# A change to a kernel

A Trainium2 kernel in raw Bass. Each change is traced through the code before it is run; then its result is given, and at the end why.

## The inputs

From the reference program:

~~~python
kernel_name = 'mk_gnn_preln_d1_gnn_r8_d11a39'
_drawn_inputs = setup_inputs
def setup_inputs(seed: int=0):
    np.random.seed(seed)
    _w = jnp.asarray
    def _rec_inputs():
        import jax
        import jax.numpy as jnp
        _gk = jax.random.key(seed)
        x = -0.0005121 + 1.001 * jax.random.normal(jax.random.fold_in(_gk, 1), (6250, 64), jnp.float32)
        src = jax.random.randint(jax.random.fold_in(_gk, 2), (200000,), 0, 6250, jnp.int32)
        dst = jax.random.randint(jax.random.fold_in(_gk, 3), (200000,), 0, 6250, jnp.int32)
        _o = jnp.argsort(dst, stable=True)
        src = src[_o]
        dst = dst[_o]
        edge_type_16 = jax.random.randint(jax.random.fold_in(_gk, 12), (200000,), 0, 16, jnp.int32)
        return (x, src, dst, edge_type_16)
    x, src, dst, edge_type_16 = _rec_inputs()
    def _L0_gnn_setup():
        import jax, jax.numpy as jnp
        import numpy as np
        N_NODES = 6250
        N_EDGES = 100000
        D_IN = 64
        D_OUT = 64
        NUM_RELS = 16
        key = jax.random.key(seed)
        k1, k2, k3, k4, k5 = jax.random.split(key, 5)
        feat = jax.random.normal(k1, (N_NODES, D_IN), dtype=jnp.float32)
        weight = jax.random.normal(k2, (NUM_RELS, D_IN, D_OUT), dtype=jnp.float32) * 0.05
        src = jax.random.randint(k3, (N_EDGES,), 0, N_NODES, dtype=jnp.int32)
        dst = jax.random.randint(k4, (N_EDGES,), 0, N_NODES, dtype=jnp.int32)
        etypes = jax.random.randint(k5, (N_EDGES,), 0, NUM_RELS, dtype=jnp.int32)
        return {'feat': feat, 'weight': weight, 'src': src, 'dst': dst, 'etypes': etypes}
    _L0_gnn_all = _L0_gnn_setup()
    _L0_gnn_in = {k: v for k, v in _L0_gnn_all.items() if k in ('weight',)}
    del _L0_gnn_all
    return {'x': x, 'src': src, 'dst': dst, 'edge_type_16': edge_type_16, 'L0_gnn_weight': _L0_gnn_in['weight']}
def setup_inputs(seed=0):
    import zlib
    import numpy as np
    out = dict(_drawn_inputs(seed))
    spreads = {}
    factors = {}
    for name, (base, spread) in spreads.items():
        noise = np.random.default_rng([zlib.crc32(name.encode()), seed]).standard_normal(out[name].shape)
        drawn = base * np.exp(spread * noise) if base else spread * noise
        out[name] = jnp.asarray(drawn.astype(out[name].dtype))
    for name, factor in factors.items():
        out[name] = (out[name] * factor).astype(out[name].dtype)
    return out
~~~

## The kernel

This version passes the check below. Parts that the changes do not touch are left out, as marked.

~~~python
import itertools
from contextlib import ExitStack
import numpy as np
import concourse.bass as bass
import concourse.mybir as mybir
F32 = mybir.dt.float32
F16 = mybir.dt.float16
BF16 = mybir.dt.bfloat16
I32 = mybir.dt.int32
ALU = mybir.AluOpType
ACT = mybir.ActivationFunctionType
AX = mybir.AxisListType.X
P = 128
EPS = 1e-5
BANK = 512
# ... lines 16 to 19 left out
def gnn_program(nc, x, src, dst, etype, weight, out):
    N, D = x.shape
    E = src.shape[0]
    R = weight.shape[0]
    NT = -(-N // P)
    NLAST = N - (NT - 1) * P
    ROW = 3 * D
    RD = R * D
    assert 2 * D == P and RD == 2 * BANK
    NS, SJ, SQ, SK, SW, GR = 140, 7, 17, 3, 32, 4
    CAP = P // 2
    XC = P // GR
    assert XC == SW
    NPR, PT = NS // 2, 2 * SJ
    NSA = P
    NSB = NS - NSA
    NGR = NS // GR
    KR, HCH, GB, MB = 22, ((0, 9), (9, SQ)), -(-SQ // 2), 9
    HPART, HRING = max(high - low for low, high in HCH), 3
    SEDGE = SJ * P
    KEYS = R * SW
    S_END = NS * SEDGE
    PJ, PW, PRING, PHOTS = 6, 32, 8, 6
    PEDGE = PJ * P
    NP = -(-(E - S_END) // PEDGE)
    PREST = E - S_END - (NP - 1) * PEDGE
    PFIRST = (PEDGE - PREST) // P
    PSKIP = PEDGE - PREST - PFIRST * P
    tiles_of = lambda m: range(PFIRST if m == NP - 1 else 0, PJ)
    rows_of = lambda m, j: slice(PSKIP if m == NP - 1 and j == PFIRST else 0, P)
    BCR = 2
    PAIRS = -(-NT // 2)
    TRING = 3
    NFULL = N // NT
    NODD = N - NFULL * NT
    EVEN, PEVEN = NFULL // 16 * 16, (NP - 1) // 16 * 16
    assert NS % GR == 0 and SQ * SK >= NT and NP <= P and NSA < NS and 3 * SEDGE <= NT * D and NFULL == P - 1 and PSKIP in (0, 32, 64, 96)
    ROUND = 1.5 * 2.0 ** 23
    T_PIECES = 1 + 5 * (PAIRS - 1) + 2 * (NT - 2 * (PAIRS - 1))
    PIECES = T_PIECES + 4
    CHUNKS = ((0, 3), (3, 6), (6, GB))
    STREAM = [(n, c) for n in range(NPR) for c in range(len(CHUNKS))]
    weigh_at = 1
    sum_at = (0, 0, 1, 2)
    def sort_pair(n, c, ahead, at):
        return n + ahead if n + ahead < NPR and c == at else None
    permuted = lambda n, c: sort_pair(n, c, 2, 0)
    turned = lambda n, c: sort_pair(n, c, 2, 1)
    spilled = lambda n, c: sort_pair(n, c, 2, 2)
    ranked = lambda n, c: sort_pair(n, c, 3, 2)
    def banks_of(n, c):
        return range(*CHUNKS[c])
    def ranges_of(n, c):
        a, b = CHUNKS[c]
        return range(2 * a, min(2 * b, SQ))
    def turns(k):
        if k == 0:
            return 0
        return (k - 1) // 5 + 1 if k < T_PIECES and (k - 1) % 5 == 0 and (k - 1) // 5 + 1 < PAIRS else None
    def product(k):
        i = (k - 1) // 5
        return i, k - 1 - 5 * i - (i + 1 < PAIRS)
    turned_by = lambda i: 0 if i == 0 else 1 + 5 * (i - 1)
    def piece_bank(k):
        return k - T_PIECES if k >= T_PIECES else 4 + turns(k) % 2 if turns(k) is not None else product(k)[1]
    def piece_before(k):
        return max((j for j in range(k) if piece_bank(j) == piece_bank(k)), default=-1)
    ET = -(-E // P)
    EREM = E - (ET - 1) * P
    EB = -(-ET // P)
    GST = 8
    GS = ET // GST
    GTAIL = ET - GS * GST
    EBFULL = E // (P * P)
    RESTQ = E // P - EBFULL * P
    gbanks = tuple((b, min(b + 4, EB)) for b in range(0, EB, 4))
# ... lines 96 to 144 stand in the diff
    added_by = lambda k: sum(adds_of(i) for i in range(k + 1))
    def target_bank(k):
        return ps[(7, 5)[k % 2]]
    def sum_place(m):
        at = GR * SW + batches[batch[m]].index(m) * PW
        return slice(at, at + PW)
    assert GR == 4 and GR * SW + max(len(ms) for ms in batches) * PW <= BANK and max(len(ms) for ms in sums_in) <= len(sum_at)
    assert 128 + 2 * SJ * NSB <= 448
    ROW_AT, RANGE_AT, SOURCE_AT, TURN_AT, KEY_LOAD_AT, WINDOW_AT, KEY_AT, KEY_TURN_AT, RELATION_AT = 6, 7, 8, 12, 16, 20, 21, 26, 30
    def gather_bank(u):
        return u % 3
    def gather_before(u):
        return max((v for v in range(max(0, u - 3), u) if gather_bank(v) == gather_bank(u)), default=-1)
    table = nc.dram_tensor("table", [NT * P * R, D], F32).ap()
    rel_dram = nc.dram_tensor("rel_dram", [NPR * SQ, P], F16).ap()
    ctx = ExitStack()
    sb = lambda name, shape, dt=F32: ctx.enter_context(nc.sbuf_tensor(name, shape, dt))
    sem = lambda name: ctx.enter_context(nc.semaphore(name))
    with ctx:
        x_sb = sb("x_sb", [P, NT, D])
        h_sb = sb("h_sb", [P, NT, D])
        res = h_sb
        late = h_sb[:, :, :].rearrange("p t d -> p (t d)")
        late_a, late_b, late_c = (late[0:NSB, i * SEDGE:(i + 1) * SEDGE] for i in range(3))
        parts = sb("parts", [P, NT, ROW], BF16)
        w_cat = sb("w_cat", [P, R, D])
        ident = sb("ident", [P, P])
        hT = sb("hT", [P, 2, P])
        row_idx = sb("row_idx", [P, PJ, NP], I32)
        key_p = sb("key_p", [P, PJ, NP])
        vals = sb("vals", [P, NS, SJ, 4], F16)
        ranges = sb("ranges", [P, PT, SQ], F16)
        ranks = sb("ranks", [P, PT, SQ])
        rank = sb("rank", [P, PT])
        spill_mask = sb("spill_mask", [P, PT], F16)
        spill_rank = sb("spill_rank", [P, NPR, PT])
        spill_hot = sb("spill_hot", [P, SJ, 2 * XC], F16)
        spill_z = sb("spill_z", [P, 2, 8])
        spill_coef = sb("spill_coef", [P, 2, 8])
        spill_terms = sb("spill_terms", [P, 2, 8])
        spill_sum = sb("spill_sum", [P, 2])
        spill_row = sb("spill_row", [P, 2], I32)
        msg_x = sb("msg_x", [P, 2, D])
        win_x = sb("win_x", [P, 2, GR * SW])
        iota_own = sb("iota_own", [P, GR * SW])
        spreadv = sb("spreadv", [P, PT, 2, SQ], F16)
        z_sb = sb("z_sb", [P, 3, 2, SQ])
        rel_row = sb("rel_row", [SQ, 2, P], F16)
        iota_key = sb("iota_key", [P, R * SW], F16)
        iota_slot = sb("iota_slot", [P, P], F16)
        iota_range = sb("iota_range", [P, SQ], F16)
        iota_win = sb("iota_win", [P, PW])
        node_id = sb("node_id", [P, SK])
        tri = sb("tri", [P, P], F16)
        ones = sb("ones", [P, P], F16)
        min_s, max_s, min_p, max_p = (sb(n, [P, 1]) for n in ("min_s", "max_s", "min_p", "max_p"))
        base_s, base_p = sb("base_s", [P, 1], I32), sb("base_p", [P, 1], I32)
        base_row = sb("base_row", [1, NS + NP], I32)
        excess = sb("excess", [P, 4])
        min_b, max_b = sb("min_b", [P, 1]), sb("max_b", [P, 1])
        base_b = sb("base_b", [P, 1], I32)
        excess_max = sb("excess_max", [P, 1])
        flag = sb("flag", [1, 1])
        flag_int = sb("flag_int", [1, 1], I32)
        accT = sb("accT", [P, NT * P + PW])
        centred = accT[:, 0:NT * D].rearrange("p (t d) -> p t d", d=D)
        squares = accT[:, NT * D:2 * NT * D].rearrange("p (t d) -> p t d", d=D)
        HOTC = HRING * SK * HPART * P // 2
        KHOTC = KR * R * SW // 2
        u1 = sb("u1", [P, HOTC + KHOTC])
        hot = u1[:, 0:HOTC].bitcast(BF16).rearrange("p (b k c) -> p b k c", b=HRING, k=SK)
        khot = u1[:, HOTC:HOTC + KHOTC].bitcast(BF16).rearrange("p (b c) -> p b c", b=KR)
        nat = {}
        at = 0
        for name, width in (("src_s", SEDGE), ("typ_s", SEDGE), ("dst_s", SEDGE), ("row_s", SEDGE), ("rel_s", SEDGE),
                            ("qid_s", SEDGE)):
            nat[name] = u1[:, at:at + width]
            at += width
        assert at <= HOTC + KHOTC
        stat_sum, stat_mean, stat_sq, stat_var, stat_std, stat_rstd = (
            u1[:, at + i * NT:at + (i + 1) * NT] for i in range(6))
        assert at + 6 * NT <= HOTC + KHOTC
        for name in ("src_p", "typ_p", "dst_p"):
            nat[name] = sb(name, [P, PEDGE])[:, :]
        g_nat = {name: u1[:, i * EB * P:(i + 1) * EB * P] for i, name in enumerate(("src", "typ", "dst", "row", "dstf"))}
        U2 = BCR * SQ * P // 2 + MB * ROW + GR * KEYS + PT * CAP // 2
# ... lines 231 to 238 left out
        slot_hot = u2[:, a0:a0 + PT * CAP // 2].bitcast(F16).rearrange("p (j z) -> p j z", j=SJ)
        u3 = sb("u3", [P, TRING * 2 * RD])
        t_out = u3[:, :].rearrange("p (k t c) -> p k t c", k=TRING, t=2)
        msg_p = u3[:, 0:PRING * PJ * D].rearrange("p (b j d) -> p b j d", b=PRING, j=PJ)
        hot_p = u3[:, PRING * PJ * D:(PRING + PHOTS * PW // D) * PJ * D].rearrange("p (b j w) -> p b j w", b=PHOTS, j=PJ)
# ... lines 244 to 248 left out
        ps = [ctx.enter_context(nc.psum_tensor(f"ps{i}", [P, BANK], F32)) for i in range(8)]
        CH = ((0, 16), (16, 32), (32, NT))
        chunk_of = lambda t: next(c for c, (a, b) in enumerate(CH) if a <= t < b)
# ... lines 252 to 263 left out
        s_ranges, s_ranked, s_slots, s_vals, s_z, s_zev, s_relT, s_relrow = (
            sem(f"s_{n}") for n in ("ranges", "ranked", "slots", "vals", "z", "zev", "relT", "relrow"))
# ... lines 266 to 272 left out
        s_hotp, s_sump, s_go = sem("s_hotp"), sem("s_sump"), sem("s_go")
# ... lines 274 to 283 left out
        fetched = lambda m: sum(len(tiles_of(k)) for k in range(m % PRING, m + 1, PRING))
# ... lines 285 to 294 left out
        def store_out(eng, which):
            n = 0
            for g, (a, b) in enumerate(out_groups):
# ... lines 298 to 312 left out
        def _(sp):
# ... lines 314 to 345 left out
            sp.dma_start(base_row[:, NS:].rearrange("o (s u) -> o s u", u=1), base_p[0:NP, :]).then_inc(s_row_p, 16)
            for g in range(2, NPR):
# ... lines 348 to 373 left out
        def _(pool):
# ... lines 375 to 379 left out
            pool.memset(tri[:, :], 1.0).then_inc(s_const, 1)
            pool.wait_ge(s_const, 2)
            pool.affine_select(out=tri[:, :], in_=tri[:, :], compare_op=ALU.is_gt, fill=0.0, base=0,
                               pattern=[[1, P]], channel_multiplier=-1).then_inc(s_const, 1)
            for tile, pattern, base, per in ((iota_range, [[1, SQ]], 0, 0), (iota_slot, [[1, P]], 0, 0),
                                             (iota_win, [[1, PW]], 0, 0), (node_id, [[P, SK]], 0, 1),
                                             (iota_key, [[1, R * SW]], 1, 0)):
# ... lines 387 to 411 left out
            def wait_for_sign():
                begun[0] += 1
                pool.wait_ge(s_go, begun[0])
            def fetch_spilled():
                w = spilled_fetch[begun[0]]
# ... lines 417 to 425 left out
            for m in range(NP):
# ... lines 427 to 429 left out
                for j in tiles_of(m):
                    while spilled_fetch[begun[0]] is not None:
# ... lines 432 to 437 left out
            while begun[0] < FETCHES:
# ... lines 439 to 458 left out
        def _(act):
# ... lines 460 to 462 left out
            for arr, name, s in ((src, "src_p", s_src_p), (etype, "typ_p", s_typ_p), (dst, "dst_p", s_dst_p)):
                there = arr[S_END:S_END + (NP - 1) * PEDGE].rearrange("(s f) -> s f", s=NP - 1)
                for low, high in ((0, PEVEN), (PEVEN, NP - 1)):
                    act.dma_start(nat[name][low:high, :].bitcast(I32), there[low:high, :]).then_inc(s, 16)
                act.dma_start(nat[name][NP - 1:NP, :].bitcast(I32), arr[E - PEDGE:E].rearrange("(s f) -> s f", s=1)).then_inc(s, 16)
# ... lines 468 to 474 left out
            def take_turned(n):
                which, a, b = n // 2, n % 2 * 4, (4, SJ)[n % 2]
                act.wait_ge(s_turn_s, n + 1)
                seen = ps[6 + n % 2][:, 0:(b - a) * NSA].rearrange("p (j s) -> p s j", s=NSA)
                to = vals[:, 0:NSA, a:b, (0, 1, 3)[which]]
                act.copy(to, seen).then_inc(s_turned_s, 1)
            def take_piece(k):
                act.wait_ge(s_tpc, k + 1)
                if k >= T_PIECES:
                    r = k - T_PIECES
                    there, a, b = (row_idx, key_p)[r // 2], r % 2 * (PJ // 2), (PJ // 2, PJ)[r % 2]
                    act.copy(there[:, a:b, :], ps[piece_bank(k)][:, 0:(b - a) * NP].rearrange("p (j s) -> p j s", s=NP)).then_inc(s_tev, 1)
                elif turns(k) is not None:
                    i = turns(k)
                    act.copy(hT[0:D * blocks_of(i), i % 2, :], ps[piece_bank(k)][0:D * blocks_of(i), 0:P]).then_inc(s_tev, 1)
                else:
# ... lines 491 to 494 left out
                    half, t = j // n, j % n
                    act.copy(t_out[:, i % TRING, t, half * BANK:(half + 1) * BANK], ps[piece_bank(k)][:, :]).then_inc(s_tev, 1)
                    if j == 2 * n - 1:
                        act.wait_ge(s_tev, k + 1)
                        rows = table[:, :].rearrange("(t p r) d -> p t (r d)", t=NT, r=R)[:, 2 * i:2 * i + n, :]
                        act.dma_start(rows, t_out[:, i % TRING, 0:n, :]).then_inc(s_tw[i % TRING], 16)
            def take_z(g):
# ... lines 502 to 505 left out
                for a in range(2):
                    rows = slice(a * CAP, (a + 1) * CAP)
                    act.copy(z_sb[rows, g % 3, :, :].rearrange("p v q -> p (v q)"),
                             ps[6][rows, a * 2 * SQ:(a + 1) * 2 * SQ]).then_inc(s_zev, 1)
            def take_rel(g):
# ... lines 511 to 513 left out
                act.copy(rel_row[:, g % 2, :], ps[6][0:SQ, 0:P]).then_inc(s_relrow, 1)
            def take_spilled(g):
# ... lines 516 to 519 left out
                act.copy(spill_z[:, w % 2, :], ps[6][:, 480:488]).then_inc(s_xzev, 1)
            def take_last(part):
                act.wait_ge(s_turn_b, part + 1)
                for i, v in (((0, 0), (1, 1)), ((0, 3),))[part]:
                    seen = ps[6][:, 128 + i * SJ * NSB:128 + (i + 1) * SJ * NSB].rearrange("p (j s) -> p s j", s=NSB)
# ... lines 525 to 549 left out
            def take_messages(n, c):
                for b in banks_of(n, c):
# ... lines 552 to 557 left out
                    act.copy(msg_s[:, u % MB, 0:width, :].rearrange("p q c -> p (q c)"),
                             ps[gather_bank(u)][:, 0:width * ROW]).then_inc(s_gev, 1)
            def take_sums(n):
# ... lines 561 to 564 left out
                for a in range(2):
                    act.copy(agg[:, n % 2 * 2 + a, :], ps[3 + a][:, :]).then_inc(s_aev, 1)
            for n, c in STREAM:
                take_messages(n, c)
                if turned(n, c):
                    take_rel(turned(n, c))
                if spilled(n, c) and spilled(n, c) % 2 == 1:
                    take_spilled(spilled(n, c))
# ... lines 573 to 576 left out
                if permuted(n, c):
                    take_z(permuted(n, c))
            take_sums(NPR - 1)
            def general(act):
                for n, (a, b) in enumerate(gbanks):
                    act.wait_ge(s_gT, n + 1)
                    act.copy(g_row[:, a * P:b * P], ps[n % 4][:, 0:(b - a) * P])
                    act.copy(g_key[:, a * P:b * P], ps[4 + n % 4][:, 0:(b - a) * P]).then_inc(s_gE, 1)
# ... lines 585 to 587 left out
        def _(dve):
            steps = [0]
            def step(ins):
                steps[0] += 1
                ins.then_inc(s_ix, 1)
# ... lines 593 to 595 left out
            def ln_step(ins):
                lns[0] += 1
                ins.then_inc(s_ln, 1)
# ... lines 599 to 630 left out
            step(dve.tensor_scalar(qid_s, rel_s, (SK - 1) / 2, 1.0 / SK, ALU.subtract, ALU.mult))
# ... lines 632 to 634 left out
            step(dve.scalar_tensor_tensor(rel_s, qid_s, float(-SK), rel_s, ALU.mult, ALU.add))
# ... lines 636 to 645 left out
            def gathered_indices():
                src_p, typ_p, dst_p = (nat[n][0:NP, :] for n in ("src_p", "typ_p", "dst_p"))
                dve.wait_ge(s_dst_p, 48)
                dve.tensor_reduce(min_p[0:NP, :], dst_p.bitcast(I32), AX, ALU.min)
                step(dve.tensor_reduce(max_p[0:NP, :], dst_p.bitcast(I32), AX, ALU.max))
                dve.tensor_scalar(base_p[0:NP, :], min_p[0:NP, :], 0.0, float(N), ALU.max, ALU.min).then_inc(s_base_p, 1)
                dve.scalar_tensor_tensor(excess[0:NP, 1:2], max_p[0:NP, :], float(1 - PW), min_p[0:NP, :], ALU.add, ALU.subtract)
                dve.wait_ge(s_src_p, 48)
                dve.wait_ge(s_typ_p, 48)
                step(dve.scalar_tensor_tensor(typ_p, src_p.bitcast(I32), float(P * R), typ_p.bitcast(I32), ALU.mult, ALU.add))
                step(dve.tensor_scalar(src_p, src_p.bitcast(I32), float(NT // 2), 1.0 / NT, ALU.subtract, ALU.mult))
                step(dve.tensor_scalar(src_p, src_p, ROUND, ROUND, ALU.add, ALU.subtract))
                dve.scalar_tensor_tensor(typ_p, src_p, float(R - NT * P * R), typ_p, ALU.mult, ALU.add)
                step(dve.tensor_scalar(dst_p, dst_p.bitcast(I32), min_p[0:NP, :], None, ALU.subtract))
                dve.nop(nofuse=True).then_inc(s_nat_p, 1)
            def sort_ranges(g):
# ... lines 662 to 667 left out
                qids = vals[:, 2 * g:2 * g + 2, :, 0:1].rearrange("p s j v -> p (s j) v").to_broadcast([P, PT, SQ])
                dve.tensor_tensor(ranges[:, :, :], qids, repeat(iota_range[:, :], PT), ALU.is_equal).then_inc(s_ranges, 1)
            def placed(hots, first, ranks, n):
                there = hots[:, :, :].rearrange("p j (a z) -> p a j z", a=2)
                places = iota_slot[:, first:first + n].rearrange("p (a j z) -> p a j z", a=1, j=1).to_broadcast([P, 2, SJ, n])
                mine = ranks.rearrange("p (a j z) -> p a j z", j=SJ, z=1).to_broadcast([P, 2, SJ, n])
                return dve.tensor_tensor(there, places, mine, ALU.is_equal)
            def sort_slots(g):
                dve.wait_ge(s_ranked, g + 1)
                dve.wait_ge(s_ranges, g + 1)
                step(dve.tensor_tensor(ranks[:, :, :], ps[6][:, 0:PT * SQ].rearrange("p (c q) -> p c q", q=SQ), ranges[:, :, :],
# ... lines 679 to 684 left out
                dve.tensor_scalar(spill_mask[:, :], rank[:, :], float(CAP), None, ALU.is_ge).then_inc(s_mask, 1)
            def sort_spilled(g):
# ... lines 687 to 689 left out
                step(dve.scalar_tensor_tensor(spill_rank[:, g, :], ps[6][:, 448:448 + PT], 1.0, spill_mask[:, :], ALU.add, ALU.mult))
# ... lines 691 to 705 left out
            def sort_values(g):
# ... lines 707 to 710 left out
                each = ranges[:, :, :].rearrange("p c (o q) -> p c o q", o=1).to_broadcast([P, PT, 2, SQ])
                mine = vals[:, 2 * g:2 * g + 2, :, 1::2].rearrange("p s j (v o) -> p (s j) v o", o=1)
                dve.tensor_tensor(spreadv[:, :, :, :], each, mine.to_broadcast([P, PT, 2, SQ]), ALU.mult).then_inc(s_vals, 1)
# ... lines 714 to 717 left out
            def last_supers(n):
# ... lines 719 to 723 left out
                if n == RANGE_AT:
                    step(dve.tensor_scalar(late_c, late_a, (SK - 1) / 2, 1.0 / SK, ALU.subtract, ALU.mult))
                    step(dve.tensor_scalar(late_c, late_c, ROUND, ROUND, ALU.add, ALU.subtract))
                if n == SOURCE_AT:
                    step(dve.scalar_tensor_tensor(late_a, late_c, float(-SK), late_a, ALU.mult, ALU.add))
# ... lines 729 to 755 left out
            for a in range(GR):
                own = slice(a * XC, (a + 1) * XC)
                for i, v, coef in ((0, 0, SK * P * R), (0, 1, R), (0, 2, 1), (1, 2, -SW), (1, 3, 1)):
                    dve.memset(spill_coef[own, i, a % 2 * 4 + v:a % 2 * 4 + v + 1], float(coef))
            step(dve.memset(iota_own[:, :], -1000.0))
            for i in range(GR):
                own = slice(i * XC, (i + 1) * XC)
                last = dve.tensor_copy(iota_own[own, own], iota_win[own, :])
            step(last)
# ... lines 765 to 773 left out
            def source_hots(n, c):
                b, part, (low, high) = n % BCR, len(HCH) * n + c, HCH[c]
                dve.wait_ge(s_bc[b], 16 * (n // BCR + 1))
                if part >= HRING:
                    last_n, last_c = divmod(part - HRING, len(HCH))
                    dve.wait_ge(s_gat, GB * last_n + -(-HCH[last_c][1] // 2))
                for k in range(SK):
                    there = min(high, (NT - k + SK - 1) // SK)
                    last = dve.tensor_scalar(hot[:, part % HRING, k, 0:(there - low) * P], bc[:, b, low * P:there * P],
                                             node_id[:, k:k + 1], None, ALU.is_equal)
                last.then_inc(s_hot, 1)
# ... lines 785 to 791 left out
            def gathered_hots(m):
# ... lines 793 to 798 left out
                dve.tensor_tensor(hot_p[:, m % PHOTS, :, :], repeat(iota_win[:, :], PJ), spread(key_p[:, :, m], PW),
                                  ALU.is_equal).then_inc(s_hotp, 1)
            def add_sums(k):
                bank = target_bank(k)
                def add(rows, base, width, at):
# ... lines 804 to 806 left out
                    dve.tensor_tensor(here, here, bank[rows, at], ALU.add).then_inc(s_add, 1)
# ... lines 808 to 813 left out
                _, bases = nc.values_load_multi_w_load_instructions(
# ... lines 815 to 819 left out
                for i, base in enumerate(bases):
                    add(slice(0, P), base, SW, slice(i * SW, (i + 1) * SW))
                if batches[k]:
                    if batches[k][0] == 0:
                        dve.wait_ge(s_row_p, 16)
                    _, bases = nc.values_load_multi_w_load_instructions(
                        base_row[0:1, NS + batches[k][0]:NS + batches[k][-1] + 1], engines=[dve.engine], min_val=0, max_val=N,
                        skip_runtime_bounds_check_because="the bases are clamped to it where they are made")
                    for m, base in zip(batches[k], bases):
                        add(slice(0 if len(tiles_of(m)) > 1 else tiles_of(m)[0] % 2 * D, P), base, PW, sum_place(m))
# ... lines 830 to 840 left out
            for n in range(NPR):
                ahead, sorting = n + 1 < NPR, n + 2 < NPR
                if sorting:
                    sort_slots(n + 2)
                    sort_values(n + 2)
                    if n + 3 < NPR:
# ... lines 847 to 857 left out
                for m in sums_in[n + 1] if ahead else ():
# ... lines 859 to 861 left out
                if n % 2 == 1 and n + 2 < NPR:
# ... lines 863 to 866 left out
                if n == NPR - 3:
# ... lines 868 to 870 left out
                if n == NPR - 2:
                    dve.wait_ge(s_excessT, 1)
                    step(dve.tensor_reduce(flag[:, :], ps[6][0:1, 0:P], AX, ALU.max))
                    dve.tensor_scalar(flag_int[:, :], flag[:, :], 0.0, None, ALU.max).then_inc(s_flag, 1)
            def last_sums(dve):
                before_last = added[0]
                add_sums(NPR // 2 - 1)
                add_sums(NPR // 2)
                all_added, added[0] = added[0], before_last
                return all_added
            def general(dve):
# ... lines 882 to 885 left out
                step(dve.scalar_tensor_tensor(g_nat["row"], g_nat["src"].bitcast(I32), float(P * R), g_nat["typ"].bitcast(I32),
# ... lines 887 to 889 left out
                step(dve.scalar_tensor_tensor(g_nat["row"], g_nat["src"], float(R - NT * P * R), g_nat["row"], ALU.mult, ALU.add))
                dve.tensor_copy(g_nat["dstf"], g_nat["dst"].bitcast(I32)).then_inc(s_gprep, 1)
                dve.wait_ge(s_gE, len(gbanks))
                with dve.Fori(0, GS + 1) as s:
                    dve.tensor_copy(g_idx[:, :], g_row[:, bass.ts(s, GST)]).then_inc(s_gix, 1)
                    for w in range(NT):
                        u = s * NT + w
                        step_key = spread(g_key[:, bass.ts(s, GST)], P)
                        dve.scalar_tensor_tensor(g_hot[:, :, :], step_key, float(-w * P), repeat(iota_slot[:, :], GST),
                                                 ALU.add, ALU.is_equal).then_inc(s_goh, 1)
                        dve.wait_ge(s_gmm, u + 1)
                        here = accT[0:D, w * P:(w + 1) * P]
                        dve.tensor_tensor(here, here, ps[0][0:D, 0:P], ALU.add).then_inc(s_gadd, 1)
                        dve.wait_ge(s_gadd, u + 1)
            general_if_over(dve, general, last_sums)
            dve.memset(excess_max[:, :], 0.0).then_inc(s_done, 1)
            for g, (a, b) in enumerate(out_groups):
                dve.wait_ge(s_oT, g + 1)
                for half in range(2):
                    for i in range(a, b, OB // 2):
                        n = min(b - i, OB // 2)
                        bank = ps[g % 4 * 2 + (i - a) // (OB // 2)][:, 0:n * P].rearrange("p (t h d) -> p t h d", h=2, d=D)
                        other = (x_sb, res)[half][:, i:i + n, :]
                        if half:
                            dve.wait_ge(s_half, 2 * g + 1 + (i > a))
                        last = dve.tensor_tensor(res[:, i:i + n, :], bank[:, :, half, :], other, ALU.add)
                        if half == 0:
                            last.then_inc(s_half, 1)
                last.then_inc(s_res, 1)
        @block.tensor
        def _(pe):
            pe.wait_ge(s_id, 2)
            pe.wait_ge(s_wc, 1)
            def piece(k):
                bank = ps[piece_bank(k)]
                if piece_before(k) >= 0:
                    pe.wait_ge(s_tev, piece_before(k) + 1)
                if k >= T_PIECES:
                    r = k - T_PIECES
                    if r == 0:
                        pe.wait_ge(s_nat_p, 1)
                    name, a, b = ("typ_p", "dst_p")[r // 2], r % 2 * (PJ // 2), (PJ // 2, PJ)[r % 2]
                    for t in range(a, b):
                        last = pe.transpose(bank[:, (t - a) * NP:(t - a + 1) * NP], nat[name][0:NP, t * P:(t + 1) * P],
                                            ident[0:NP, 0:NP])
                elif turns(k) is not None:
                    i = turns(k)
                    n = blocks_of(i)
                    pe.wait_ge(s_h, chunk_of(2 * i + n - 1) + 1)
                    last = pe.transpose(bank[0:n * D, 0:P], h_sb[:, 2 * i:2 * i + n, :].rearrange("p t d -> p (t d)"), ident[:, :])
                else:
                    i, j = product(k)
                    n = blocks_of(i)
                    pe.wait_ge(s_tev, turned_by(i) + 1)
                    half, t = j // n, j % n
                    last = pe.matmul(bank[:, :], hT[t * D:(t + 1) * D, i % 2, :],
                                     w_cat[t * D:(t + 1) * D, half * R // 2:(half + 1) * R // 2, :].rearrange("i r o -> i (r o)"),
                                     start=True, stop=True)
                last.then_inc(s_tpc, 1)
            def turn_s(n):
                name, a, b = ("qid_s", "rel_s", "dst_s")[n // 2], n % 2 * 4, (4, SJ)[n % 2]
                if n >= 2:
                    pe.wait_ge(s_turned_s, n - 1)
                for j in range(a, b):
                    last = pe.transpose(ps[6 + n % 2][:, (j - a) * NSA:(j - a + 1) * NSA],
                                        nat[name][0:NSA, j * P:(j + 1) * P], ident[0:NSA, 0:NSA])
                last.then_inc(s_turn_s, 1)
            def turn_excess():
                pe.wait_ge(s_excess, 1)
# ... lines 959 to 964 stand in the diff
                    for j in range(SJ):
                        at = 128 + (i * SJ + j) * NSB
                        last = pe.transpose(ps[6][:, at:at + NSB], of[:, j * P:(j + 1) * P], ident[0:NSB, 0:NSB])
                last.then_inc(s_turn_b, 1)
            def sort_ranks(g):
                if g == TURN_AT + 3:
                    pe.wait_ge(s_turned_b, 2)
                if g == KEY_TURN_AT + 3:
                    pe.wait_ge(s_turned_b, 3)
                if g == 0:
                    pe.wait_ge(s_turned_s, 6)
                    pe.wait_ge(s_const, 8)
                pe.wait_ge(s_ranges, g + 1)
                if g >= 1:
# ... lines 979 to 991 stand in the diff
                pe.wait_ge(s_vals, g + 1)
                values = spreadv[:, :, :, :].rearrange("p (a j) v q -> p a j (v q)", j=SJ)
# ... lines 994 to 1010 stand in the diff
                pe.wait_ge(s_relrow, g + 1)
                if g >= 2:
                    pe.wait_ge(s_xzev, g // 2)
                at = g % 2 * 2 * XC
# ... lines 1015 to 1020 stand in the diff
                pe.transpose(ps[6][0:SQ, 0:P], z_sb[:, g % 3, 0, :], ident[:, :]).then_inc(s_relT, 1)
            piece(0)
            for i in range(PAIRS + 1):
                for k in range(1 + 5 * i, min(6 + 5 * i, PIECES)):
                    piece(k)
                if i == 0:
                    pe.wait_ge(s_nat_q, 1)
                    for n in range(4):
                        turn_s(n)
                if i == 1:
                    pe.wait_ge(s_nat_k, 1)
                    turn_s(4)
                    turn_s(5)
                if i == 3:
                    sort_ranks(0)
                if i == 5:
                    sort_permute(0)
                if i == 6:
                    rank_spilled(0)
                    sort_turn(0)
                if i == 11:
                    permute_spilled(0)
                if i == 12:
                    sort_ranks(1)
                if i == 18:
                    sort_permute(1)
                if i == 19:
                    rank_spilled(1)
                    sort_turn(1)
                if i == 22:
# ... lines 1051 to 1061 stand in the diff
                for q in ranges_of(n, c):
                    u = n * GB + q // 2
                    part = len(HCH) * n + (q >= HCH[1][0])
                    at = q - HCH[part % 2][0]
                    if at == 0:
                        pe.wait_ge(s_hot, part + 1)
                    if q % 2 == 0 and gather_before(u) >= 0:
                        pe.wait_ge(s_gev, gather_before(u) + 1)
                    there = ps[gather_bank(u)][:, q % 2 * ROW:(q % 2 + 1) * ROW]
                    blocks = range(q * SK, min(q * SK + SK, NT))
                    if n == 0 and chunk_of(blocks[-1]) < 2:
                        pe.wait_ge(s_split, chunk_of(blocks[-1]) + 1)
                    elif n == 0:
                        pe.wait_ge(s_rest, 4)
                    for t in blocks:
                        last = pe.matmul(there, hot[:, part % HRING, t - q * SK, at * P:(at + 1) * P], parts[:, t, :],
                                         start=t == blocks[0], stop=t == blocks[-1])
                        if ends_bank(q, t):
                            last.then_inc(s_gat, 1)
                        else:
                            spot(last)
            def sum_sorted(n, c):
                if n >= 1 and c == 0:
                    pe.wait_ge(s_aev, 2 * n)
                def sums(q, part, half, keys=slice(0, KEYS)):
                    u, v = n * GB + q // 2, n * SQ + q
                    for a in range(2):
# ... lines 1089 to 1094 stand in the diff
                    pe.wait_ge(s_gev, n * GB + b + 1)
                    for q in both:
                        pe.wait_ge(s_khot, n * SQ + q + 1)
                        sums(q, 0, 0)
                        spot(sums(q, 1, 1))
                    if len(both) == 2:
                        for q in both:
                            sums(q, 2, q % 2).then_inc(s_agg, 1)
                    else:
                        sums(q, 2, 0, slice(0, KEYS // 2))
                        sums(q, 2, 1, slice(KEYS // 2, KEYS)).then_inc(s_agg, 1)
            def weigh(g):
                k = g + 1
                pe.wait_ge(s_aev, (g + 1) * GR)
                if added_by(k - 2) > 0:
                    pe.wait_ge(s_add, added_by(k - 2))
                pe.wait_ge(s_gx[g % 2], 16 * (g // 2 + 1))
                pe.wait_ge(s_xwin, g + 1)
                for r in range(R):
                    half, first = r % 2, r < 2
                    last = pe.matmul(target_bank(k)[half * D:(half + 1) * D, 0:GR * SW], w_cat[:, r, :], agg[:, :, r * SW:(r + 1) * SW],
                                     start=first, stop=r >= R - 2)
                    if r < R - 1:
                        spot(last)
                    if r == R // 2 - 1:
                        pe.matmul(target_bank(k)[0:D, 0:GR * SW], msg_x[:, g % 2, :], win_x[:, g % 2, :], start=False, stop=False)
                last.then_inc(s_fl, 1)
            def sum_gathered(m):
                pe.wait_ge(s_hotp, m + 1)
                pe.wait_ge(s_gp[m % PRING], 16 * fetched(m))
                if added_by(batch[m] - 2) > 0:
                    pe.wait_ge(s_add, added_by(batch[m] - 2))
                tiles = tiles_of(m)
                for j in tiles:
# ... lines 1129 to 1135 stand in the diff
                    rank_spilled(turned(n, c))
                    sort_turn(turned(n, c))
                if spilled(n, c):
                    permute_spilled(spilled(n, c))
                if c == 2 and n in (TURN_AT, KEY_TURN_AT):
                    turn_last((TURN_AT, KEY_TURN_AT).index(n))
                if i:
                    sum_sorted(*STREAM[i - 1])
                for m, at in zip(sums_in[n], sum_at):
                    if c == at:
                        sum_gathered(m)
                if permuted(n, c):
                    sort_permute(permuted(n, c))
                if ranked(n, c):
                    sort_ranks(ranked(n, c))
                if n >= 2 and n % 2 == 0 and c == weigh_at:
# ... lines 1152 to 1157 stand in the diff
                pe.wait_ge(s_gprep, 1)
                for n, (a, b) in enumerate(gbanks):
                    for name, bank in (("row", ps[n % 4]), ("dstf", ps[4 + n % 4])):
                        for k in range(a, b):
                            last = pe.transpose(bank[:, (k - a) * P:(k - a + 1) * P], g_nat[name][:, k * P:(k + 1) * P], ident[:, :])
                    last.then_inc(s_gT, 1)
                pe.wait_ge(s_gE, len(gbanks))
                def supertile(s, tiles):
                    for k in range(tiles):
                        pe.wait_ge(s_gg[k], 16 * (s + 1))
                        pe.nop(nofuse=True)
                    with pe.Fori(0, NT) as w:
                        pe.wait_ge(s_goh, s * NT + w + 1)
                        for k in range(tiles):
                            rows = EREM if tiles < GST and k == tiles - 1 else P
                            last = pe.matmul(ps[0][0:D, 0:P], g_msg[0:rows, k, :], g_hot[0:rows, k, :],
                                             start=k == 0, stop=k == tiles - 1)
                        last.then_inc(s_gmm, 1)
                with pe.Fori(0, GS) as s:
                    supertile(s, GST)
                supertile(GS, GTAIL)
            general_if_over(pe, general)
            pe.wait_ge(s_done, 1)
            for g, (a, b) in enumerate(out_groups):
                if g >= 4:
                    pe.wait_ge(s_res, g - 3)
                for t in range(a, b):
                    bank, i = ps[g % 4 * 2 + (t - a) // (OB // 2)], (t - a) % (OB // 2)
                    last = pe.transpose(bank[:, i * P:(i + 1) * P], accT[:, t:t + (P - 1) * NT + 1:NT], ident[:, :])
                last.then_inc(s_oT, 1)
def kernel(x, src, dst, edge_type_16, L0_gnn_weight):
    from concourse import bacc
    from concourse.bass_utils import run_bass_kernel_spmd
    given = {"x": x, "src": src, "dst": dst, "edge_type": edge_type_16, "weight": L0_gnn_weight}
    arrays = {name: np.ascontiguousarray(a) for name, a in given.items()}
    nc = bacc.Bacc("TRN2", target_bir_lowering=False, num_devices=1)
    aps = [nc.dram_tensor(name, a.shape, mybir.dt.from_np(a.dtype), kind="ExternalInput").ap()
           for name, a in arrays.items()]
    out = nc.dram_tensor("out", arrays["x"].shape, F32, kind="ExternalOutput").ap()
    gnn_program(nc, *aps, out)
    run = run_bass_kernel_spmd(nc, [arrays], core_ids=[0])
    return run.results[0]["out"]
~~~

## The check

Each version is built for the chip and then run in the instruction-level simulator with its race detector on. The run must end, and the outputs must be finite and agree with the reference within bounds. A version can fail by a data race, a semaphore race, a deadlock, NaN or inf, wrong values, a read of memory that it has not written, or a refusal by the build. The simulator fills memory that was never written with NaN and refuses most reads of bytes that still belong to an earlier tile. The race detector takes semaphore waits and drains, with what follows from them, as order. Queue order serves between TensorE's matmuls and transposes, except in the row-tile case below; on another engine it does not order a compute instruction's write after an earlier compute instruction's read, whatever the distance. It also counts as data races, when nothing orders them, two engines on one PSUM bank and 32-partition quadrant, reads included; two matmuls from different row tiles of one tiling mode into one bank and quadrant; and two Pool instructions in which different Q7 cores both read or both write the same 16 partitions, the cores being counted from each operand's start partition. A wait on an engine's compute instruction covers its earlier compute instructions. Most reads of SBUF or PSUM bytes last written under another tensor's name are refused, padding included.

## Change 1, to the kernel above

~~~diff
--- before.py
+++ after.py
@@ -96,49 +96,69 @@
     PALL = sum(len(tiles_of(m)) for m in range(NP))
     before = lambda m: m * PJ
     ends_bank = lambda q, t: t == NT - 1 or q % 2 == 1 and t == q * SK + SK - 1
-    spots, starts, now = [], [], 0.0
-    for i, (n, c) in enumerate(STREAM):
-        if c == 0:
-            starts.append(now)
-        now += 0.1
-        for q in ranges_of(n, c):
-            for t in range(q * SK, min(q * SK + SK, NT)):
-                now += 0.082
-                if not ends_bank(q, t):
-                    spots.append(now)
-        now += 0.38 * (turned(n, c) is not None) + 0.31 * (spilled(n, c) is not None)
-        if i:
-            now += 0.14
-            for b in banks_of(*STREAM[i - 1]):
-                for q in range(2 * b, min(2 * b + 2, SQ)):
-                    now += 0.214
-                    spots.append(now)
-                now += 0.214 if 2 * b + 1 < SQ else 0.107
-        now += 0.5 * (c == 0 and n > 0) + 0.22 * (permuted(n, c) is not None) + 0.45 * (ranked(n, c) is not None)
-        if n >= 2 and n % 2 == 0 and c == weigh_at:
-            for r in range(R):
-                now += 0.13
-                if r < R - 1:
-                    spots.append(now)
-    starts.append(now)
-    FIRST, LAST, LANDED, LEAST = 0.0, now - 24.0, 5.0, 1.2
+    def way(sums_in):
+        spots, starts, now = [], [], 0.0
+        def series(us, n):
+            spots.extend(now + us * (i + 1) for i in range(n - 1))
+            return now + us * n
+        for i, (n, c) in enumerate(STREAM):
+            if c == 0:
+                starts.append(now)
+            now += 0.1
+            for q in ranges_of(n, c):
+                for t in range(q * SK, min(q * SK + SK, NT)):
+                    now += 0.082
+                    if not ends_bank(q, t):
+                        spots.append(now)
+            if turned(n, c) is not None:
+                now = series(0.025, SJ) + 0.2
+            if spilled(n, c) is not None:
+                now = series(0.044, SJ)
+            if i:
+                now += 0.14
+                for b in banks_of(*STREAM[i - 1]):
+                    for q in range(2 * b, min(2 * b + 2, SQ)):
+                        now += 0.214
+                        spots.append(now)
+                    if 2 * b + 1 < SQ:
+                        now += 0.214
+                        spots.append(now)
+                    else:
+                        now += 0.107
+            for m, at in zip(sums_in[n], sum_at):
+                if c == at:
+                    now = series(0.06, len(tiles_of(m)))
+            if permuted(n, c) is not None:
+                now = series(0.03, SJ)
+            if ranked(n, c) is not None:
+                now = series(0.065, SJ)
+            if n >= 2 and n % 2 == 0 and c == weigh_at:
+                now = series(0.13, R)
+        return spots, starts + [now]
+    LANDED, LEAST = 7.0, 1.35
     FETCHES = PALL + NGR
-    spilled_fetch, tile_time, go_spots = [], [], []
+    _, starts = way([[m for m in range(NP) if m * NPR // NP == n] for n in range(NPR)])
+    tile_time, spilled_fetch = [], []
+    for i in range(FETCHES):
+        at = (starts[-1] - 24.0) * i / FETCHES
+        four = i - len(tile_time)
+        spills = four < NGR and starts[2 * four + 1] <= at or len(tile_time) == PALL
+        spilled_fetch.append(four if spills else None)
+        if not spills:
+            tile_time.append(at)
+    place = [min(n for n in range(NPR) if starts[n] >= tile_time[before(m) + len(tiles_of(m)) - 1] + 1.4 + LANDED or n == NPR - 1)
+             for m in range(NP)]
+    sums_in = [[m for m in range(NP) if place[m] == n] for n in range(NPR)]
+    spots, starts = way(sums_in)
+    go_spots = []
     due = 0.0
     for i in range(FETCHES):
-        at = FIRST + (LAST - FIRST) * i / FETCHES
-        four = i - len(tile_time)
-        spills = four < NGR and starts[2 * four + 1] <= at or len(tile_time) == PALL
-        at = max(at, starts[2 * four + 1]) if spills else at
+        at = (starts[-1] - 24.0) * i / FETCHES
+        if spilled_fetch[i] is not None:
+            at = max(at, starts[2 * spilled_fetch[i] + 1])
         go = min((s for s in range(len(spots)) if spots[s] >= due), key=lambda s: abs(spots[s] - at))
         due = spots[go] + LEAST
         go_spots.append(go)
-        spilled_fetch.append(four if spills else None)
-        if not spills:
-            tile_time.append(max(at, spots[go]))
-    place = [min(n for n in range(NPR) if starts[n] >= tile_time[before(m) + len(tiles_of(m)) - 1] + 1.4 + LANDED or n == NPR - 1)
-             for m in range(NP)]
-    sums_in = [[m for m in range(NP) if place[m] == n] for n in range(NPR)]
     batch = [place[m] // 2 for m in range(NP)]
     batches = [[m for m in range(NP) if batch[m] == k] for k in range(NPR // 2 + 1)]
     adds_of = lambda k: GR * (k >= 1) + len(batches[k])
@@ -959,6 +979,12 @@
                 pe.wait_ge(s_relrow, NPR)
                 pe.wait_ge(s_xzev, NGR)
                 pe.transpose(ps[6][0:1, 0:P], excess_max[:, :], ident[:, :]).then_inc(s_excessT, 1)
+            signs, passed = set(go_spots), [None]
+            def spot(ins):
+                if passed[0] in signs:
+                    ins.then_inc(s_go, 1)
+                if passed[0] is not None:
+                    passed[0] += 1
             def turn_last(part):
                 pe.wait_ge(s_nat_b, part + 1)
                 for i, of in enumerate(((late_c, late_a), (late_c,))[part]):
@@ -979,13 +1005,15 @@
                     pe.wait_ge(s_relrow, g)
                 if g >= 2:
                     pe.wait_ge(s_xzev, g // 2)
-                pe.matmul(ps[6][:, 0:PT * SQ], tri[:, :], ranges[:, :, :].rearrange("p c q -> p (c q)"), start=True, stop=False)
+                spot(pe.matmul(ps[6][:, 0:PT * SQ], tri[:, :], ranges[:, :, :].rearrange("p c q -> p (c q)"), start=True, stop=False))
                 to = ps[6][:, 0:PT * SQ].rearrange("p (s j q) -> p s j q", s=2, j=SJ)
                 of = ranges[:, :, :].rearrange("p (s j) q -> p s j q", j=SJ)
                 for j in range(SJ - 1):
                     n = SJ - 1 - j
                     earlier = of[:, :, j:j + 1, :].to_broadcast([P, 2, n, SQ])
                     last = pe.matmul(to[:, :, j + 1:, :], ones[:, :], earlier, start=False, stop=j == SJ - 2)
+                    if j < SJ - 2:
+                        spot(last)
                 last.then_inc(s_ranked, 1)
             def sort_permute(g):
                 pe.wait_ge(s_slots, g + 1)
@@ -994,17 +1022,21 @@
                 for j in range(SJ):
                     last = pe.matmul(ps[6][:, 0:4 * SQ].rearrange("p (a c) -> p a c", a=2), slot_hot[:, j, :], values[:, :, j, :],
                                      start=j == 0, stop=j == SJ - 1)
+                    if j < SJ - 1:
+                        spot(last)
                 last.then_inc(s_z, 1)
             def rank_spilled(g):
                 pe.wait_ge(s_zev, 2 * (g + 1))
                 pe.wait_ge(s_mask, g + 1)
-                pe.matmul(ps[6][:, 448:448 + PT], tri[:, :], spill_mask[:, :], start=True, stop=False)
+                spot(pe.matmul(ps[6][:, 448:448 + PT], tri[:, :], spill_mask[:, :], start=True, stop=False))
                 to = ps[6][:, 448:448 + PT].rearrange("p (s j) -> p s j", j=SJ)
                 of = spill_mask[:, :].rearrange("p (s j) -> p s j", j=SJ)
                 for j in range(SJ - 1):
                     n = SJ - 1 - j
                     last = pe.matmul(to[:, :, j + 1:], ones[:, :], of[:, :, j:j + 1].to_broadcast([P, 2, n]), start=False,
                                      stop=j == SJ - 2)
+                    if j < SJ - 2:
+                        spot(last)
                 last.then_inc(s_srank, 1)
             def permute_spilled(g):
                 pe.wait_ge(s_shot, g + 1)
@@ -1015,6 +1047,8 @@
                 for j in range(SJ):
                     last = pe.matmul(ps[6][at:at + 2 * XC, 480:488].rearrange("p (a v) -> p a v", a=2), spill_hot[:, j, :],
                                      vals[:, 2 * g:2 * g + 2, j, :], start=j == 0, stop=j == SJ - 1)
+                    if j < SJ - 1:
+                        spot(last)
                 last.then_inc(s_xz, 1)
             def sort_turn(g):
                 pe.wait_ge(s_zev, 2 * (g + 1))
@@ -1051,11 +1085,6 @@
                     permute_spilled(1)
                 if i == 23:
                     sort_ranks(2)
-            signs, passed = set(go_spots), [0]
-            def spot(ins):
-                if passed[0] in signs:
-                    ins.then_inc(s_go, 1)
-                passed[0] += 1
             def gather(n, c):
                 if n == 0 and c == 0:
                     pe.wait_ge(s_tev, PIECES)
@@ -1089,6 +1118,8 @@
                         rows = slice(a * CAP, (a + 1) * CAP)
                         last = pe.matmul(ps[3 + a][half * D:(half + 1) * D, keys], msg_s[rows, u % MB, q % 2, part * D:(part + 1) * D],
                                          khot[rows, v % KR, keys], start=q == 0 and part < 2, stop=(q, part) == (SQ - 1, 2))
+                        if part == 2 and half == 1 and q % 2 == 1 and a == 0:
+                            spot(last)
                     return last
                 for b in banks_of(n, c):
                     both = range(2 * b, min(2 * b + 2, SQ))
@@ -1129,7 +1160,10 @@
                     rows, half = rows_of(m, j), j % 2
                     last = pe.matmul(target_bank(batch[m])[half * D:(half + 1) * D, sum_place(m)], msg_p[rows, m % PRING, j, :],
                                      hot_p[rows, m % PHOTS, j, :], start=j < tiles[0] + 2, stop=j >= PJ - 2)
+                    if j < PJ - 1:
+                        spot(last)
                 last.then_inc(s_sump, 1)
+            passed[0] = 0
             for i, (n, c) in enumerate(STREAM):
                 gather(n, c)
                 if turned(n, c):
@@ -1152,6 +1186,8 @@
                     weigh(n // 2 - 1)
                 if n == NPR - 2 and c == 1:
                     turn_excess()
+            assert passed[0] == len(spots)
+            passed[0] = None
             sum_sorted(*STREAM[-1])
             weigh(NGR - 1)
             def general(pe):
~~~

### Trace

1. Hunks in order.
- Hunk 1 (build-time schedule): the timing model becomes `way(sums_in)`, called twice. `LANDED` goes 5.0 to 7.0 and `LEAST` 1.2 to 1.35. It alters `spots`, `starts`, `tile_time`, `spilled_fetch`, `place`, `sums_in`, `batch`, `batches`, `go_spots`.
- Hunk 2: `spot` moves up and `passed` starts at `None`. Touches `s_go`.
- Hunks 3 and 4: `spot` is added on matmuls into `ps[6]` in `sort_ranks`, `sort_permute`, `rank_spilled`.
- Hunk 5: the same in `permute_spilled`.
- Hunk 6: the old `spot` is removed.
- Hunk 7: `spot` is added inside `sums` (banks `ps[3 + a]`).
- Hunk 8: `spot` is added in `sum_gathered`, and `passed[0] = 0` precedes the stream loop.
- Hunk 9: `assert passed[0] == len(spots)`, then `passed[0] = None`.
No operand, buffer or bank changes.

2. Constants. NT = 49, NPR = 70, NGR = 35, GB = 9, S_END = 140·896 = 125440, PEDGE = 768. NP = ceil(74560/768) = 98. PREST = 74560 − 74496 = 64, PFIRST = 704//128 = 5, PSKIP = 64. So `tiles_of(97)` is the single tile j = 5. PALL = 97·6 + 1 = 583 and FETCHES = 618.

3. Does the count of `spot` calls equal `len(spots)`? `series(us, n)` adds n − 1 spots.
- gather: one spot per matmul that does not end a bank, on both sides.
- `rank_spilled`: 1 + (j = 0..4) = 6, against `series(0.025, SJ)` = 6.
- `permute_spilled`: j = 0..5 gives 6, against 6.
- `sort_permute`: 6 against 6. `sort_ranks`: 1 + 5 = 6 against 6.
- `weigh`: r < 15 gives 15, against `series(0.13, R)` = 15.
- `sum_sorted`, bank with two ranges: `spot(sums(q, 1, 1))` twice, plus `sums(q, 2, q % 2)` for odd q with half = 1 and a = 0 once, in all 3. The model has 2 + 1 = 3. For bank 8, q = 16 is even, so `q % 2 == 1` never holds: 1 against 1.
- `sum_gathered`: six tiles give 5 against 5. For m = 97, `j < PJ - 1` is false at j = 5: 0 against 0. Both sides use `zip(sums_in[n], sum_at)` on the final `sums_in`.
- The guards `if turned(n, c):` and `is not None` agree, because the returned pair is at least 2.
- The prologue calls `sort_ranks(0)` and the others with `passed[0]` at `None`. `None in signs` is false and nothing is counted. The closing `sum_sorted(*STREAM[-1])` and `weigh(NGR - 1)` run after the reset to `None`.
The order within a chunk also matches: gather, turned, spilled, sorted sums, gathered sums, permuted, ranked, weigh. The assertion holds.

4. Does any instruction get two increments? Each new spot excludes the last matmul of its group, which carries `s_ranked`, `s_z`, `s_srank`, `s_xz` or `s_sump`. In `sums` the spot is on a = 0, while `.then_inc(s_agg, 1)` goes on the returned a = 1 matmul. Each instruction has at most one increment.

5. `s_go`. All increments are +1 on TensorE matmuls. The Trainium skill, page TensorE, states that matmuls start and end in program order. `due = spots[go] + LEAST` makes the go spots distinct and rising, so `signs` has 618 members and `pool.wait_ge(s_go, begun[0])` can reach 618. A tiled matmul pair in `sums` (a = 0 and a = 1 are different row tiles, banks 3 and 4) increments different semaphores where both carry an increment; each `s_go` value has one source because matmuls start and end in program order.

6. Model time per pair. Base 0.3, gather 49·0.082 = 4.018, turned 0.375, spilled 0.308, sorted sums 0.42 + 17·0.214 + 8·0.214 + 0.107 = 5.877, permuted 0.21, ranked 0.455, weigh 2.08 every second pair = 1.04, gathered sums 1.4·0.36 = 0.504. The mean is about 13.09, and the total about 70·13.09 − 8 ≈ 908. Fetch spacing is (908 − 24)/618 ≈ 1.43, above LEAST = 1.35. The `min` over spots needs a spot at or after `due` for i = 617. The widest gaps between spots are near 0.4, and the mean overshoot is near 0.1, so the step is about 1.43 to 1.47. The drift over 618 fetches is at worst some 20 units against a margin of 24, and likely far less. The generator stays non-empty, though narrowly in the worst estimate.

7. Build assertions. One m takes six fetches, 8.6 units, plus spills. A pair of about 13 units holds one or two sums, and a batch of two pairs (26.2 units) holds at most 4. That gives 128 + 4·32 = 256 ≤ 512 and `len(ms) <= 4`. The last tile is at about 883; adding 8.4 gives 891, near the start of the last pairs, so pair 69 holds at most two.

8. Can PE wait in `sum_gathered(m)` on `s_gp` for a fetch whose go spot lies later in PE's own stream? `tile_time` is now the nominal `at` of the first model, and no longer `max(at, spots[go])`. The margin is 1.4 + 7.0 = 8.4 units. Two things use it up.
- The first model spreads sums as `m * NPR // NP`, which places sums in pair 0. The second shifts them up to three pairs later. `starts` then differ by about 0.4 to 1.4, and the totals are equal.
- Go lag. A spilled fetch is raised to `starts[2 * four + 1]`, which in the first model is already at most `at`, so that adds under 1. After a lag, catch-up picks the first spot at or past `due`. In gather stretches the step is about 1.39, and in sum stretches up to 1.5. In the five 0.025 to 0.065 series it is close to 1.36. The lag drifts little per pair, and without lag the nearest spot on either side of `at` is taken.
A deadlock needs about 8 units of accumulated lag. The sum over 618 picks cannot be done exactly by hand. The estimate stays below 8, since the added spots make the grid finer.

9. Ring `msg_p` (PRING = 8). The fetch of m must follow the sum of m − 8, whose place is at most 8.4 + 13 + 9 ≈ 30 units after its last tile. Seven m later is about 63 units. The wait in Pool's lines 427 to 429 is left out; the time order allows it without a cycle. `hot_p` (6 slots) and the spilled fetch waits are also in left-out lines. `weigh(g)` runs in pair 2g + 2, while spill g is signalled near `starts[2g + 1]`, more than a pair earlier.

10. Data order. `sum_gathered` keeps its waits on `s_hotp`, `s_gp` and `s_add`: the first is for `m + 1`, the second is computed from `fetched`, and the third is computed from `batch`, so it follows the new placement. `s_go` paces only. The first go spot stays inside the stream, after `pe.wait_ge(s_tev, PIECES)`. For m = 97, `add(slice(... tiles_of(m)[0] % 2 * D, P)` reads only half 1, whichever batch holds it. The edge batches are adjusted by `added_by`.

11. Weighing. The new assertion balances, increments are single, and no memory access changes. The remaining risks are a PE–Pool deadlock from go lag, and an empty `min` at build. The riskiest access is `sum_gathered` reading `msg_p`, closed by `pe.wait_ge(s_gp[m % PRING], 16 * fetched(m))` with the 8.4 margin keeping it satisfiable. The version is expected to pass.

Verdict before the run: it passes the check (chance of passing: 77 in 100).

### Result

The version deadlocked.

~~~text
DeadlockException: Deadlock detected!
simulate(): machine quiescent with 5 timeline(s) still parked — deadlock:
  Core 0: PL waits for PE, PE waits for PL.
  The program has branches, so an instruction said to be still to come may never run.
  Core 0: PL is stuck at I-2688 (RegisterMove, just before kernel.py:454): s_go (Sem180) is 513 and must be >= 514. PE I-29531 (Matmult, kernel.py:1161) would add 1, but comes 1 instruction after I-29530, where PE is stuck; 104 more instructions would add to it.
  Core 0: PE is stuck at I-29530 (EventSemaphore, just before kernel.py:1161): s_gp0 (Sem170) is 1040 and must be >= 1056. PL I-2689 (DMACopy, kernel.py:454) would add 16, but comes 1 instruction after I-2688, where PL is stuck; 12 more instructions would add to it.
  Core 0: DVE is stuck at I-12686 (EventSemaphore, just before kernel.py:710): s_srank (Sem155) is 59 and must be >= 60. PE I-29576 (Matmult, kernel.py:1036) would add 1, but comes 40 instructions after I-29530, where PE is stuck; 10 more instructions would add to it.
  Core 0: ACT is stuck at I-5882 (EventSemaphore, just before kernel.py:528): s_z (Sem146) is 59 and must be >= 60. PE I-29545 (Matmult, kernel.py:1023) would add 1, but comes 14 instructions after I-29530, where PE is stuck; 10 more instructions would add to it.
  Core 0: SP is stuck at I-368 (DMACopy, kernel.py:354): s_relrow (Sem149) is 59 and must be >= 60. ACT I-5896 (TensorCopy, kernel.py:534) would add 1, but comes 10 instructions after I-5882, where ACT is stuck; 10 more instructions would add to it.
~~~

## Trying a fix

PL, inside its fetches, needs `s_go` at 514. PE is stopped by `s_gp0` at 1040 of 1056 = 16·66, so in `sum_gathered(80)`, at `fetched(80)`; 81·6 tiles plus 28 spills are 514 fetches. The missing increment sits on the first matmul after that wait. Step 8 dismissed this lag. `place` uses nominal times about 1.43 apart, but picks obey `LEAST = 1.35`. On the 0.214 grid of sorted sums, six gaps give 1.284, so each pick takes seven, 1.498. Gather regains only about 0.036 a pick (17·0.082 = 1.394), and over some 56 pairs the lag passes the 8.4 allowed by `1.4 + LANDED`. One repair is to let picks keep the nominal pace. A floor below 1.284 does so; raising `LANDED` would only postpone the drift. 1.25 still exceeds the old 1.2.

~~~diff
--- before.py
+++ after.py
@@ -136,5 +136,5 @@
                 now = series(0.13, R)
         return spots, starts + [now]
-    LANDED, LEAST = 7.0, 1.35
+    LANDED, LEAST = 7.0, 1.25
     FETCHES = PALL + NGR
     _, starts = way([[m for m in range(NP) if m * NPR // NP == n] for n in range(NPR)])
~~~

With 1.25 the steps are 1.284 in sorted sums, 1.312 in gather and 1.3 in `weigh`, all under 1.43, so a lag from a wide gap is recovered instead of growing and the 8.4 margin holds. Counts of spots and placement do not change. The new risk is an earlier go meeting a left-out Pool ring wait, or a later fault hidden so far; eight message slots make the first unlikely. Chance of passing: 88 in 100.

The patched version passed the check.

The run confirms that 1.25 removes the deadlock; it was not run on a chip. The patch cures the fault for these constants and gives up part of the wider minimum gap. No line ties `tile_time` to `go_spots`. "would only postpone the drift" is too strong: the picks end at 618, so a large enough `LANDED` might cover the lag, if the placement assertions and the message ring still held; that was not run. For m = 80, passing 8.4 was not enough, as its sum lies some 3.7 into the pair.

## Why change 1 failed

The rule comes from the code: a tile's `s_go` sign must precede, in PE's stream, the `sum_gathered` that waits for that tile. Before the change, `place` came from `tile_time.append(max(at, spots[go]))`, so sums followed late signs. The change uses `tile_time.append(at)` and picks `go_spots` afterwards. A chip would hang too: the waits are unsatisfiable on any schedule, a cause the Trainium skill's Debugging Trainium Hangs page names.

The trace in hindsight. Step 8 asked the right question and closed it on an estimate: "The estimate stays below 8, since the added spots make the grid finer." It assumed, without summing, that lag drifts little.

Step 6 had already written a step of "about 1.43 to 1.47" and a drift of "at worst some 20 units", but tested that only against the 24 at the end, never against the 8.4 margin. By hand, fetch 513 is nominally at 734.5 and its sign fell near 746.6: a mean step of 1.455 against 1.432, some 12 units of lag. Step 11 then relied on "the 8.4 margin keeping it satisfiable", which is false for the same reason. Both versions were built and run, so the empty `min` that step 6 feared did not occur in either build.

Five corrections. The widest gap is about 0.58 (0.025 + 0.2 + 0.14 + 0.214 after `turned`), not "near 0.4". For m = 80 the deadlock needed about 12 units of lag, not "about 8". Step 8's claim that a spilled fetch's start is "already at most `at`" fails for the last one: `four` = 34 is forced by `len(tile_time) == PALL`, and `starts[69]` is about 898.6 against an `at` of about 883.4, though this plays no part in the deadlock. Step 9's "more than a pair earlier" leaves out the lag: `weigh(g)` begins some 20 units after `starts[2g + 1]`, so a sign some 12 units late comes less than a pair before it; the run did not stop there. Step 1's "No operand, buffer or bank changes" and step 11's "no memory access changes" overlook that `batch` feeds `target_bank` and `sum_place`, so a sum moved to another batch writes another place in PSUM; this did not cause the failure either.

To carry over. When a change places a consumer from nominal times while the producer's start signs are chosen later under a minimum gap, round that gap up to the spot grid, sum its net excess over the nominal spacing up to each sign, and compare the total with the distance from the sign's nominal time to the consumer that waits for it. A removed `max(at, spots[go])` means no line keeps the sign ahead of the wait.
